# A change to a kernel

A Trainium2 kernel in raw Bass. Each change is traced through the code before it is run; then its result is given, and at the end why.

## The inputs

From the reference program:

~~~python
kernel_name = 'mk_audio_tower_d1_tok_audfeat512_r4_48f5ca'
~~~

The reference program's inputs, by name, type and shape:

~~~text
x: float32 [4, 32, 750]
L0_tok_W_ve: float32 [128, 32]
L0_tok_b_ve: float32 [128]
L0_tok_W_lin: float32 [128, 128]
L0_tok_b_lin: float32 [128]
L0_attn_basis: float32 [128, 128]
L0_attn_shared_q_w: float32 [128, 128]
L0_attn_shared_k_w: float32 [128, 128]
L0_attn_v_coeffs: float32 [128, 128]
L0_attn_o_coeffs: float32 [128, 128]
L0_attn_decay_logits: float32 [4]
L0_attn_out_scale: float32 []
L0_ffn_W1: float32 [128, 128]
L0_ffn_b1: float32 [128]
L0_ffn_W2: float32 [128, 128]
L0_ffn_b2: float32 [128]
~~~

## The kernel

This version passes the check below. Parts that the changes do not touch are left out, as marked.

~~~python
from contextlib import ExitStack
import concourse.bass as bass
from concourse import mybir
F32 = mybir.dt.float32
F32R = mybir.dt.float32r
ALU = mybir.AluOpType
ACT = mybir.ActivationFunctionType
B, CH, T = 4, 32, 750
D = 128
H, HD = 4, 32
C = 125
NC = T // C
W4 = B * C
STK = 3 * CH + 2
ALPHA = 0.1
EPS_LN = 1e-5
EPS_L2 = 1e-12
NBUF = 3
assert NC * C == T and B * CH == 128 and H * HD == D
def build(nc, x, W_ve, b_ve, W_lin, b_lin, basis, wq, wk, v_coeffs, o_coeffs, logits, out_scale,
          W1, b1, W2, b2, out):
    with ExitStack() as ctx:
        def sb(name, shape, dt=F32):
            return ctx.enter_context(nc.sbuf_tensor(name, shape, dt))
        def sem(name):
            return ctx.enter_context(nc.semaphore(name))
        IC = sb("ident_and_centring", [D, 2, D])
# ... lines 28 to 31 left out
        w_lin = sb("w_lin", [D, D])
        ve_raw = sb("ve_raw", [D, CH + 1])
        VE = sb("ve_stack", [D, STK])
        BL = sb("b_lin_stack", [D, STK])
# ... lines 36 to 46 left out
        proj_T = sb("proj_T", [D, 3, STK])
        proj_rep = sb("proj_rep", [D, 3, B, CH])
        basis_ct = sb("basis_ct", [D, STK])
        tr4 = sb("tr4", [D, 4, D])
# ... lines 51 to 53 left out
        w_stk = sb("w_stk", [STK, 4 * D], F32R)
        Q0, K0, V0, H0 = 0, D, 2 * D, 3 * D
        gram = sb("gram", [D, 3, B, CH])
        gram_lin = sb("gram_lin", [D, 3])
        gram_c = sb("gram_c", [C, 3])
# ... lines 59 to 62 left out
        before = sb("before", [C, C])
# ... lines 64 to 72 left out
        last10 = sb("last10", [D, 1])
        s_lr = sb("s_lr", [D, T])
        s_rl = sb("s_rl", [D, T])
        z = sb("z", [D, T])
        z_hi = sb("z_hi", [D, T], F32R)
        z_lo = sb("z_lo", [D, T], F32R)
        z_stk = sb("z_stk", [STK, NC, B, C], F32R)
        quad = sb("quad", [D, 3, T])
        ss = sb("ss", [C, 3, NC * B])
# ... lines 82 to 88 left out
        def bufs(name, shape):
            return [sb(f"{name}{n}", shape) for n in range(NBUF)]
# ... lines 91 to 110 left out
        kv_ps = ctx.enter_context(nc.psum_tensor("kv_ps", [128, 1024], F32))
        hx_ps, qr_ps, kf_ps, f2_ps, s0_ps, s1_ps = (
            ctx.enter_context(nc.psum_tensor(n, [128, 512], F32))
            for n in ("hx_ps", "qr_ps", "kf_ps", "f2_ps", "s0_ps", "s1_ps"))
        st_ps, at_ps = kv_ps[:, 0:512], kv_ps[:, 512:1024]
        sc_ps = [s0_ps, s1_ps]
        gram3 = at_ps[:, 0:3 * STK].rearrange("p (a b) -> p a b", a=3)
        x_in, lin_in, ve_in, bl_in, qk_in, bas_in, vo_in, f_in, row_in, dec_in = (
            sem(n) for n in ("x_in", "lin_in", "ve_in", "bl_in", "qk_in", "bas_in", "vo_in", "f_in",
                             "row_in", "dec_in"))
        pool_c, pool_pw, dv_c = sem("pool_c"), sem("pool_pw"), sem("dv_c")
        ident_ok, centre_ok, bl0_ok, lo_ok, mask_ok, tril_ok, ones_ok = (
            sem(n) for n in ("ident_ok", "centre_ok", "bl0_ok", "lo_ok", "mask_ok", "tril_ok", "ones_ok"))
        b1_in, osc_in, dec_u = sem("b1_in"), sem("osc_in"), sem("dec_u")
        one_ok, before_ok, table_ok, keypow_ps = (sem(n) for n in ("one_ok", "before_ok", "table_ok", "keypow_ps"))
        exp_ok, dec_ok, pow_ok, dmask_ok, keypow_ok, half_ok = (
            sem(n) for n in ("exp_ok", "dec_ok", "pow_ok", "dmask_ok", "keypow_ok", "half_ok"))
        ve_ok = sem("ve_ok")
        linT_ps, linT_ok, hrep_ps, projT_ps, projT_ok, qkrep_ps, qkT_ps, qkT_ok = (
            sem(n) for n in ("linT_ps", "linT_ok", "hrep_ps", "projT_ps", "projT_ok", "qkrep_ps",
                             "qkT_ps", "qkT_ok"))
        bct_ps, bct_ok, tr4_ps, tr4_ok, w2T_ps, w2T_ok, vo_ps, oT_ok = (
            sem(n) for n in ("bct_ps", "bct_ok", "tr4_ps", "tr4_ok", "w2T_ps", "w2T_ok", "vo_ps", "oT_ok"))
        rep_ok, kz_ok, whi_h, whi_qk, whi_v = (sem(n) for n in ("rep_ok", "kz_ok", "whi_h", "whi_qk", "whi_v"))
        whi_ok, wstk_ok = sem("whi_ok"), sem("wstk_ok")
        gram_ps, gramc_ps, gram_ok, gramc_ok = (
            sem(n) for n in ("gram_ps", "gramc_ps", "gram_ok", "gramc_ok"))
        z_ok, zhi_ok, zlo_ok, zstk_v, zstk_d, zstk_a, zone_ok = (
            sem(n) for n in ("z_ok", "zhi_ok", "zlo_ok", "zstk_v", "zstk_d", "zstk_a", "zone_ok"))
        quad_ps, quad_ok, ss_ps, ss_ok, pw_ok, scale_ok, stat_v = (
            sem(n) for n in ("quad_ps", "quad_ok", "ss_ps", "ss_ok", "pw_ok", "scale_ok", "stat_v"))
        (qkT_s, qT_ok, kT_ok, kv_s, kd_ok, vs_ok, h_s, h_ok, score_s, prob_ok, qd_ok, rT_s, rT_ok, st_s, st_ok,
         stm_ok, at_s, h2_ok, bn_ok, mv_ok, ve2_ok, rstd2_ok, xn_ok, xT_s, xT_ok, f1_s, gT_ok, h2b_ok, f2_s,
         y_ok) = (
            sem(n) for n in ("qkT_s", "qT_ok", "kT_ok", "kv_s", "kd_ok", "vs_ok", "h_s", "h_ok", "score_s",
                             "prob_ok", "qd_ok", "rT_s", "rT_ok", "st_s", "st_ok", "stm_ok", "at_s", "h2_ok",
                             "bn_ok", "mv_ok", "ve2_ok", "rstd2_ok", "xn_ok", "xT_s", "xT_ok", "f1_s", "gT_ok",
                             "h2b_ok", "f2_s", "y_ok"))
        out_ok = [sem(f"out_ok{n}") for n in range(NBUF)]
        GROUPS = [(NC - 1, NC), (0, NC - 1)]
        MID = 3 * C
        QUADS = [[(a, T - C, T, qr_ps, a * C) for a in range(3)],
                 [(0, 0, MID, kf_ps, 0), (1, 0, MID, f2_ps, 0), (2, 0, MID, s0_ps, 0),
                  (0, MID, T - C, s1_ps, 0), (1, MID, T - C, s1_ps, T - C - MID), (2, MID, T - C, kf_ps, 0)]]
        def span(whole, halves, part):
            return (whole, 0, B) if part is None else (halves[part], part * B // 2, (part + 1) * B // 2)
        def out_bank(i, b):
            return st_ps if i == NC - 1 and b >= B // 2 else at_ps
        def batches(part):
            return (0, B) if part is None else (part * B // 2, (part + 1) * B // 2)
        block = ctx.enter_context(nc.Block())
        @block.sync
        def _(sp):
            sp.dma_start(xt[:, :], x.rearrange("b c t -> (b c) t")).then_inc(x_in, 16)
            sp.dma_start(ve_raw[:, 0:CH], W_ve).then_inc(ve_in, 16)
            sp.dma_start(ve_raw[:, CH:CH + 1], b_ve.unsqueeze(1)).then_inc(ve_in, 16)
            sp.dma_start(wqk[:, 0:D], wq).then_inc(qk_in, 16)
            sp.dma_start(wqk[:, D:2 * D], wk).then_inc(qk_in, 16)
            sp.dma_start(w_basis[:, :], basis).then_inc(bas_in, 16)
            sp.dma_start(w_vc[:, :], v_coeffs).then_inc(vo_in, 16)
            sp.dma_start(w_oc[:, :], o_coeffs).then_inc(vo_in, 16)
            sp.dma_start(w_1[:, :], W1).then_inc(f_in, 16)
            sp.dma_start(w_2[:, :], W2).then_inc(f_in, 16)
            for part, src in enumerate((z_hi, z_lo, z_hi)):
                sp.wait_ge((zhi_ok, zlo_ok, zhi_ok)[part], 2)
                for b in range(B):
                    sp.dma_start(z_stk[part * CH:(part + 1) * CH, 0:NC - 1, b, :].bitcast(F32),
                                 src[CH * b:CH * b + CH, 0:(NC - 1) * C].bitcast(F32)
                                 .rearrange("p (c t) -> p c t", t=C)).then_inc(zstk_d, 16)
            for i in range(NC - 1):
                c = NC - 1 - i
                sp.wait_ge(y_ok, i + 1)
                sp.dma_start(out[:, c * C:(c + 1) * C, :].rearrange("b t f -> t b f"),
                             y[i % NBUF][:, :, :]).then_inc(out_ok[i % NBUF], 16)
            for part, b0 in enumerate((0, B // 2)):
                sp.wait_ge(y_ok, NC + part)
                sp.dma_start(out[b0:b0 + B // 2, 0:C, :].rearrange("b t f -> t b f"),
                             y[(NC - 1) % NBUF][:, b0:b0 + B // 2, :]).then_inc(out_ok[(NC - 1) % NBUF], 16)
            for n in range(NBUF):
                sp.wait_ge(out_ok[n], 16 * (NC // NBUF + (n == (NC - 1) % NBUF)))
        @block.gpsimd
        def _(pool):
# ... lines 193 to 197 left out
            pool.wait_ge(ident_ok, 1)
            pool.memset(z_stk[3 * CH:STK, NC - 1, :, :].bitcast(F32), 1.0).then_inc(zone_ok, 1)
            pool.dma_start(lg_row[:, :], logits.unsqueeze(0).broadcast_to([C, H])).then_inc(dec_in, 16)
            pool.dma_start(lg_col[:, :], logits.unsqueeze(1).unsqueeze(2).broadcast_to([H, HD, 1]))\
# ... lines 202 to 211 left out
                               base=0, pattern=[[-HD, H], [0, HD]], channel_multiplier=1).then_inc(pool_c, 1)
            pool.wait_ge(pool_c, 4)
            pool.affine_select(out=block_mask[:, :, :], in_=block_mask[:, :, :], compare_op=ALU.is_ge, fill=0.0,
                               base=HD - 1, pattern=[[HD, H], [0, HD]], channel_multiplier=-1)\
                .then_inc(mask_ok, 1)
            pool.dma_start(osc[:, :], out_scale.unsqueeze(0).broadcast_to([D, 1])).then_inc(osc_in, 16)
            pool.dma_start(b1_col[:, :], b1.unsqueeze(1)).then_inc(b1_in, 16)
            pool.wait_ge(f_in, 32)
            for w in (w_1, w_2):
                pool.affine_select(out=w[:, :], in_=w[:, :], compare_op=ALU.is_ge, fill=0.0, base=0,
                                   pattern=[[-1, D]], channel_multiplier=1).then_inc(tril_ok, 1)
            pool.dma_start(b2_row[:, :], b2.unsqueeze(0).broadcast_to([C, D])).then_inc(row_in, 16)
            pool.wait_ge(mask_ok, 1)
            pool.tensor_copy(ones_blk[:, 1, :], block_mask[:, :, 0]).then_inc(ones_ok, 1)
            pool.tensor_scalar(ones_blk[:, 0, :], block_mask[:, :, 0], 1.0 / D, None, ALU.mult)\
                .then_inc(ones_ok, 1)
            pool.memset(minus_half[:, :], -0.5).then_inc(half_ok, 1)
            pool.wait_ge(ones_ok, 2)
            pool.wait_ge(half_ok, 1)
            pool.memset(z_stk[3 * CH:STK, 0:NC - 1, :, :].bitcast(F32), 1.0).then_inc(zone_ok, 1)
            pool.wait_ge(zone_ok, 2)
            pool.memset(kT[1][:, :, :, :], 0.0).then_inc(kz_ok, 1)
            def distance(i):
                n = i % NBUF
                pool.wait_ge(qT_ok, i + 1)
                pool.wait_ge(pow_ok, 1)
                if i > NBUF:
                    pool.wait_ge(rT_s, i - NBUF + 1)
                pool.tensor_tensor(q_dec[n][:, :, :], qT[n][:, :, :],
                                   qry_pow.unsqueeze(1).broadcast_to([D, B, C]), ALU.mult).then_inc(qd_ok, 1)
            def mask_state(i):
                n = i % NBUF
                pool.wait_ge(st_ok, i + 1)
                if i >= NBUF:
                    pool.wait_ge(rT_s, i - NBUF + 2)
                pool.tensor_tensor(state_m[n][:, :, :], state[n][:, :, :],
                                   block_mask[:, :, :].rearrange("p h d -> p (h d)").unsqueeze(1)
                                   .broadcast_to([D, B, D]), ALU.mult).then_inc(stm_ok, 1)
            def rsqrt(i, part=None):
                n, (b0, b1) = i % NBUF, batches(part)
                pool.wait_ge(mv_ok, B * i + b1)
                pool.tensor_scalar(ve2[n][:, b0:b1], mv[n][:, b0:b1, 1], EPS_LN, None, ALU.add).then_inc(ve2_ok, 1)
                pool.wait_ge(ve2_ok, i + 1 + (part or 0))
                pool.tensor_tensor(rstd2[n][:, b0:b1], ve2[n][:, b0:b1], minus_half[:, b0:b1], ALU.pow)\
                    .then_inc(rstd2_ok, 1)
            def add_b2(i, part=None):
                n, (b0, b1) = i % NBUF, batches(part)
                pool.wait_ge(row_in, 16)
                if i >= NBUF:
                    pool.wait_ge(y_ok, i - NBUF + 1)
                pool.tensor_tensor(h2_b[n][:, b0:b1, :], h2[n][:, b0:b1, :],
                                   b2_row[:, :].unsqueeze(1).broadcast_to([C, b1 - b0, D]), ALU.add)\
                    .then_inc(h2b_ok, 1)
            for i in range(NC - 1):
# ... lines 266 to 268 left out
                add_b2(i)
            for part in range(2):
                rsqrt(NC - 1, part)
            for part in range(2):
                add_b2(NC - 1, part)
        @block.scalar
        def _(act):
            act.dma_start(w_lin[:, :], W_lin).then_inc(lin_in, 16)
            act.dma_start(b_lin_col[:, 0:1], b_lin.unsqueeze(1)).then_inc(bl_in, 16)
            act.wait_ge(dv_c, 1)
            act.activation(table_in[:, :], xd[:, 0:1], ACT.Exp).then_inc(table_ok, 1)
            act.wait_ge(linT_ps, 1)
            act.activation(lin_T[:, :], kv_ps[:, 0:2 * D], ACT.Copy).then_inc(linT_ok, 1)
            act.wait_ge(projT_ps, 1)
            act.activation(proj_T[:, 0, :], hx_ps[:, 0:STK], ACT.Copy).then_inc(projT_ok, 1)
            act.wait_ge(hrep_ps, 1)
            act.activation(w_hi[:, H0:H0 + D], s1_ps[0:STK, 0:D], ACT.Copy).then_inc(whi_h, 1)
            act.wait_ge(qkrep_ps, 1)
            act.activation(w_hi[:, Q0:V0], qr_ps[0:STK, 0:2 * D], ACT.Copy).then_inc(whi_qk, 1)
            def q_out(i):
                act.wait_ge(qkT_s, 2 * i + 1)
                if i >= NBUF:
                    act.wait_ge(qd_ok, i - NBUF)
                    act.wait_ge(score_s, H * (i - NBUF + 1))
                act.activation(qT[i % NBUF][:, :, :].rearrange("p b t -> p (b t)"), qr_ps[:, 0:W4], ACT.Copy)\
                    .then_inc(qT_ok, 1)
            def k_out(i, heads=range(H)):
                act.wait_ge(qkT_s, 2 * i + 2)
                if i < 2:
                    act.wait_ge(kz_ok, i + 1)
                else:
                    act.wait_ge(score_s, H * (i - 1))
                for h in heads:
                    rows = slice(h * HD, (h + 1) * HD)
                    act.activation(kT[i % 2][rows, h, :, :].rearrange("p b t -> p (b t)"), kf_ps[rows, 0:W4],
                                   ACT.Copy).then_inc(kT_ok, 1)
            def h_out(i):
                act.wait_ge(h_s, i + 1)
                if i >= NBUF:
                    act.wait_ge(h2_ok, B * (i - NBUF + 1))
                act.activation(h_tok[i % NBUF][:, :, :].rearrange("p b f -> p (b f)"), hx_ps[0:C, :], ACT.Copy)\
                    .then_inc(h_ok, 1)
            def r_out(i):
                act.wait_ge(rT_s, i + 1)
                if i >= NBUF:
                    act.wait_ge(at_s, i - NBUF + 1)
                act.activation(rT[i % NBUF][:, :, :].rearrange("p b t -> p (b t)"), qr_ps[:, 0:W4], ACT.Copy)\
                    .then_inc(rT_ok, 1)
            def ffn_in(i, part=None):
                n, (ps, b0, b1) = i % NBUF, span(hx_ps, (hx_ps, s0_ps), part)
                act.wait_ge(xT_s, i + 1 + (part or 0))
                if i >= NBUF:
                    act.wait_ge(f1_s, i - NBUF + 1)
                act.activation(xT[n][:, b0:b1, :].rearrange("p b t -> p (b t)"), ps[:, b0 * C:b1 * C], ACT.Copy)\
                    .then_inc(xT_ok, 1)
            def ffn_gelu(i, part=None):
                n, (ps, b0, b1) = i % NBUF, span(f2_ps, (f2_ps, s1_ps), part)
                act.wait_ge(f1_s, i + 1 + (part or 0))
                if i == 0:
                    act.wait_ge(b1_in, 16)
                if i >= NBUF:
                    act.wait_ge(f2_s, i - NBUF + 1)
                act.activation(gT[n][:, b0:b1, :].rearrange("p b t -> p (b t)"), ps[:, b0 * C:b1 * C], ACT.Gelu,
                               bias=b1_col[:, 0:1]).then_inc(gT_ok, 1)
            def roots(group):
                c0, c1 = GROUPS[group]
                act.wait_ge(ss_ok, 3 * (group + 1))
                act.activation(nrm[:, :, c0 * B:c1 * B], ss[:, :, c0 * B:c1 * B], ACT.Sqrt).then_inc(pw_ok, 1)
            act.wait_ge(bct_ps, 1)
            act.activation(basis_ct[:, :], f2_ps[:, 0:STK], ACT.Copy).then_inc(bct_ok, 1)
            act.wait_ge(zhi_ok, 1)
            for b in range(B):
                act.activation(z_stk[2 * CH:3 * CH, NC - 1, b, :],
                               z_hi[CH * b:CH * b + CH, (NC - 1) * C:T].bitcast(F32), ACT.Copy)\
                    .then_inc(zstk_a, 1)
            act.wait_ge(dec_in, 32)
            act.activation(dec_row[:, 0, :], lg_row[:, :], ACT.Exp, scale=-1.0).then_inc(exp_ok, 1)
            act.activation(dec_col[:, 0:1], lg_col[:, :], ACT.Exp, scale=-1.0).then_inc(exp_ok, 1)
            q_out(0)
            k_out(0, range(0, H // 2))
            act.wait_ge(tr4_ps, 1)
            act.activation(tr4[:, :, :].rearrange("p a b -> p (a b)"), st_ps, ACT.Copy)\
                .then_inc(tr4_ok, 1)
            act.wait_ge(vo_ps, 1)
            act.activation(w_hi[:, V0:H0], f2_ps[0:STK, 0:D], ACT.Copy).then_inc(whi_v, 1)
            h_out(0)
            act.wait_ge(vo_ps, 2)
            act.wait_ge(w2T_ps, 1)
            act.wait_ge(osc_in, 16)
            act.activation(o_T[:, :], kv_ps[:, 0:D], ACT.Copy, scale=osc[:, 0:1]).then_inc(oT_ok, 1)
            act.activation(w2_T[:, :], kv_ps[:, D:2 * D], ACT.Copy).then_inc(w2T_ok, 1)
            k_out(0, range(H // 2, H))
            roots(0)
            r_out(0)
            q_out(1)
            k_out(1)
            roots(1)
            h_out(1)
            act.activation(table_in[:, :], xd[:, 0:1], ACT.Gelu).then_inc(table_ok, 1)
            for i in range(1, NC):
                r_out(i)
                if i < NC - 1:
                    q_out(i + 1)
                    k_out(i + 1, [0])
                ffn_in(i - 1)
                if i < NC - 1:
                    k_out(i + 1, [1, 2])
                ffn_gelu(i - 1)
                if i < NC - 1:
                    k_out(i + 1, [3])
                    h_out(i + 1)
            for half in range(2):
                ffn_in(NC - 1, half)
                ffn_gelu(NC - 1, half)
        @block.vector
        def _(dve):
            dve.memset(xd[:, 0:1], 0.0).then_inc(dv_c, 1)
            dve.memset(lo_rows[:, :], 0.0).then_inc(lo_ok, 1)
            dve.wait_ge(lo_ok, 1)
            dve.memset(lo_rows[2 * CH:3 * CH, :], -1.0).then_inc(lo_ok, 1)
            dve.memset(keep[:, :], 1.0 - ALPHA).then_inc(dv_c, 1)
            dve.memset(first_one[:, 1:C + 1], 0.0).then_inc(one_ok, 1)
            dve.memset(first_one[:, 0:1], 1.0).then_inc(one_ok, 1)
            dve.wait_ge(ident_ok, 1)
            dve.tensor_scalar(centre, ident, -1.0 / D, None, ALU.add).then_inc(centre_ok, 1)
            dve.tensor_scalar(lo_rows[3 * CH:STK, :], ident[3 * CH:STK, STK - 1:STK], -1.0, None, ALU.mult)\
                .then_inc(lo_ok, 1)
            dve.wait_ge(x_in, 16)
            dve.tensor_tensor(xd[:, 1:T], xt[:, 1:T], xt[:, 0:T - 1], ALU.subtract).then_inc(dv_c, 1)
            dve.wait_ge(ve_in, 32)
            dve.tensor_scalar(VE[:, 0:3 * CH].rearrange("p (a c) -> p a c", a=3),
                              ve_raw[:, 0:CH].unsqueeze(1).broadcast_to([D, 3, CH]), 0.5 * ALPHA, None,
                              ALU.mult).then_inc(ve_ok, 1)
            dve.tensor_copy(VE[:, 3 * CH:STK], ve_raw[:, CH:CH + 1].broadcast_to([D, 2])).then_inc(ve_ok, 1)
            dve.wait_ge(bl_in, 16)
            dve.wait_ge(bl0_ok, 1)
            dve.tensor_copy(BL[:, 3 * CH:STK], b_lin_col[:, 0:1].broadcast_to([D, 2])).then_inc(bl0_ok, 1)
            dve.wait_ge(dv_c, 3)
            dve.tensor_scalar(last10[:, :], xd[:, T - 1:T], 1.0 / ALPHA, None, ALU.mult).then_inc(dv_c, 1)
            dve.tensor_tensor_scan(s_lr[:, :], keep[:, :], xd[:, :], 0.0, ALU.mult, ALU.add).then_inc(dv_c, 1)
            dve.wait_ge(dv_c, 4)
            dve.tensor_tensor_scan(s_rl[:, ::-1], keep[:, :], xd[:, ::-1], last10[:, 0:1], ALU.mult,
                                   ALU.add).then_inc(dv_c, 1)
            dve.wait_ge(dv_c, 6)
            def split_z(t0, t1, k):
                dve.wait_ge(z_ok, k)
                dve.tensor_copy(z_hi[:, t0:t1], z[:, t0:t1]).then_inc(zhi_ok, 1)
                dve.wait_ge(zhi_ok, k)
                dve.tensor_tensor(z_lo[:, t0:t1], z[:, t0:t1], z_hi[:, t0:t1].bitcast(F32), ALU.subtract)\
                    .then_inc(zlo_ok, 1)
            dve.tensor_tensor(z[:, T - C:T], s_lr[:, T - C:T], s_rl[:, T - C:T], ALU.add).then_inc(z_ok, 1)
            split_z(T - C, T, 1)
            for part, src in ((0, z_hi), (1, z_lo)):
                dve.wait_ge((zhi_ok, zlo_ok)[part], 1)
                for b in range(B):
                    dve.tensor_copy(z_stk[part * CH:(part + 1) * CH, NC - 1, b, :],
                                    src[CH * b:CH * b + CH, (NC - 1) * C:T].bitcast(F32)).then_inc(zstk_v, 1)
            def stack_w(ps, c0, c1, hi_ok):
                dve.wait_ge(hi_ok, 1)
                dve.scalar_tensor_tensor(out=w_stk[:, c0:c1], in0=w_hi[:, c0:c1].bitcast(F32),
                                         scalar=lo_rows[:, 0:1], in1=ps, op0=ALU.mult, op1=ALU.add)\
                    .then_inc(wstk_ok, 1)
            dve.wait_ge(lo_ok, 3)
            stack_w(qr_ps[0:STK, 0:2 * D], Q0, V0, whi_qk)
            stack_w(s1_ps[0:STK, 0:D], H0, H0 + D, whi_h)
            dve.wait_ge(qkT_ps, 1)
            dve.tensor_copy(proj_T[:, 1:3, :].rearrange("p a b -> p (a b)"), at_ps[:, 0:2 * STK])\
                .then_inc(qkT_ok, 1)
            dve.wait_ge(qkT_ok, 1)
            dve.wait_ge(projT_ok, 1)
            dve.tensor_copy(proj_rep[:, :, :, :], proj_T[:, :, 0:CH].unsqueeze(2).broadcast_to([D, 3, B, CH]))\
                .then_inc(rep_ok, 1)
            dve.wait_ge(exp_ok, 2)
            dve.tensor_scalar(dec_row[:, 1, :], dec_row[:, 0, :], 1.0, None, ALU.add).then_inc(dec_u, 1)
            dve.tensor_scalar(dec_col[:, 1:2], dec_col[:, 0:1], 1.0, None, ALU.add).then_inc(dec_u, 1)
            dve.wait_ge(dec_u, 2)
            dve.reciprocal(dec_row[:, 2, :], dec_row[:, 1, :]).then_inc(dec_ok, 1)
            dve.reciprocal(dec_col[:, 2:3], dec_col[:, 1:2]).then_inc(dec_ok, 1)
            dve.wait_ge(dec_ok, 2)
            dve.wait_ge(before_ok, 1)
            dve.wait_ge(one_ok, 2)
            for h in range(H):
                ins = dve.tensor_tensor_scan(dmask[:, h, ::-1], dec_row[:, 2, h:h + 1].broadcast_to([C, C]),
                                             before[:, ::-1], 0.0, ALU.mult, ALU.add)
            ins.then_inc(dmask_ok, 1)
            dve.tensor_tensor_scan(powers[:, :], dec_col[:, 2:3].broadcast_to([D, C + 1]), first_one[:, :],
                                   0.0, ALU.mult, ALU.add).then_inc(pow_ok, 1)
            dve.tensor_tensor(z[:, 0:T - C], s_lr[:, 0:T - C], s_rl[:, 0:T - C], ALU.add).then_inc(z_ok, 1)
            split_z(0, T - C, 2)
            stack_w(f2_ps[0:STK, 0:D], V0, H0, whi_v)
            dve.wait_ge(gram_ps, 1)
            dve.wait_ge(mask_ok, 1)
            for a in range(3):
                dve.tensor_tensor(gram[:, a, :, :], gram3[:, a, 0:CH].unsqueeze(1).broadcast_to([D, B, CH]),
                                  block_mask[:, :, :], ALU.mult).then_inc(gram_ok, 1)
            dve.tensor_scalar(gram_lin[:, :], gram3[:, :, 3 * CH], 2.0, None, ALU.mult).then_inc(gram_ok, 1)
            dve.tensor_scalar(gram_c[:, 0:1], at_ps[0:C, 3 * STK:3 * STK + 1], 1.0 / D, EPS_LN, ALU.mult, ALU.add)\
                .then_inc(gram_ok, 1)
            dve.tensor_copy(gram_c[:, 1:3], at_ps[0:C, 3 * STK + 1:3 * STK + 3]).then_inc(gram_ok, 1)
            def quads(group):
                for k, (a, t0, t1, bank, col) in enumerate(QUADS[group]):
                    dve.wait_ge(quad_ps, 3 if group == 0 else (4, 5, 6, 8, 8, 9)[k])
                    dve.scalar_tensor_tensor(out=quad[:, a, t0:t1], in0=bank[:, col:col + t1 - t0],
                                             scalar=gram_lin[:, a:a + 1], in1=z[:, t0:t1], op0=ALU.add,
                                             op1=ALU.mult).then_inc(quad_ok, 1)
            def sums(group):
                c0, c1 = GROUPS[group]
                dve.wait_ge(ss_ps, group + 1)
                for a in range(3):
                    dve.tensor_scalar(ss[:, a, c0 * B:c1 * B], (hx_ps, f2_ps)[group][0:C, (a * NC + c0) * B:(a * NC + c1) * B],
                                      gram_c[:, a:a + 1], EPS_LN if a == 0 else 0.0, ALU.add, ALU.max)\
                        .then_inc(ss_ok, 1)
            def scales(group):
                k, cols = 5 * group, slice(GROUPS[group][0] * B, GROUPS[group][1] * B)
                dve.wait_ge(pw_ok, group + 1)
                dve.reciprocal(rstd[:, cols], nrm[:, 0, cols]).then_inc(stat_v, 1)
                dve.wait_ge(stat_v, k + 1)
                rb = rstd[:, cols].unsqueeze(1).broadcast_to([C, 2, cols.stop - cols.start])
                dve.tensor_tensor(nrm2[:, :, cols], nrm[:, 1:3, cols], rb, ALU.mult).then_inc(stat_v, 1)
                dve.wait_ge(stat_v, k + 2)
                dve.tensor_scalar(nrm2[:, :, cols], nrm2[:, :, cols], EPS_L2, None, ALU.max).then_inc(stat_v, 1)
                dve.wait_ge(stat_v, k + 3)
                dve.reciprocal(rec[:, :, cols], nrm2[:, :, cols]).then_inc(stat_v, 1)
                dve.wait_ge(stat_v, k + 4)
                dve.tensor_tensor(sc_qk[:, :, cols], rec[:, :, cols], rb, ALU.mult).then_inc(stat_v, 1)
                dve.wait_ge(stat_v, k + 5)
                dve.tensor_tensor(sc_v[:, cols], sc_qk[:, 1, cols], rstd[:, cols], ALU.mult).then_inc(scale_ok, 1)
            kv = kv_ps[0:C, :].rearrange("p (b f) -> p b f", b=B)
            def probs(i, h):
                if h == 0 and i == 0:
                    dve.wait_ge(dmask_ok, 1)
                if h == 0 and i >= 2:
                    dve.wait_ge(rT_s, i - 1)
                dve.wait_ge(score_s, H * i + h + 1)
                dve.tensor_tensor(prob[i % 2][:, h, :, :],
                                  sc_ps[h % 2][0:C, 0:W4].rearrange("p (b t) -> p b t", b=B),
                                  dmask[:, h, :].unsqueeze(1).broadcast_to([C, B, C]), ALU.mult)\
                    .then_inc(prob_ok, 1)
            def keys(i):
                n = i % NBUF
                dve.wait_ge(kv_s, 2 * i + 2)
                if i == 0:
                    dve.wait_ge(keypow_ok, 1)
                if i >= NBUF:
                    dve.wait_ge(st_s, i - NBUF + 1)
                dve.tensor_tensor(k_dec[n][:, :, :], kv[:, :, 0:D],
                                  key_pow[:, :].unsqueeze(1).broadcast_to([C, B, D]), ALU.mult).then_inc(kd_ok, 1)
            def values(i):
                n, c = i % NBUF, NC - 1 - i
                dve.wait_ge(kv_s, 2 * i + 2)
                dve.wait_ge(scale_ok, 1 if i == 0 else 2)
                if i >= NBUF:
                    dve.wait_ge(rT_s, i - NBUF + 1)
                dve.tensor_tensor(v_sc[n][:, :, :], kv[:, :, D:2 * D],
                                  sc_v[:, c * B:c * B + B].unsqueeze(2)
                                  .broadcast_to([C, B, D]), ALU.mult).then_inc(vs_ok, 1)
            def carry_on(i):
# ... lines 526 to 531 left out
                else:
                    dve.wait_ge(st_ok, i)
                    dve.wait_ge(pow_ok, 1)
                    dve.scalar_tensor_tensor(
                        out=new, in0=state[(i - 1) % NBUF][:, :, :].rearrange("p b f -> p (b f)"),
                        scalar=chunk_pow, in1=st_ps, op0=ALU.mult, op1=ALU.add).then_inc(st_ok, 1)
            def last_sum(i, part=None):
                n, (ps, b0, b1) = i % NBUF, span(hx_ps, (kf_ps, qr_ps), part)
                dve.wait_ge(f2_s, i + 1 + (part or 0))
                dve.wait_ge(h2b_ok, i + 1 + (part or 0))
                if i >= NBUF:
                    dve.wait_ge(out_ok[n], 16 * (i // NBUF))
                dve.tensor_tensor(y[n][:, b0:b1, :], ps[0:C, b0 * D:b1 * D].rearrange("p (b f) -> p b f", f=D),
                                  h2_b[n][:, b0:b1, :], ALU.add).then_inc(y_ok, 1)
            def residual(i, part=None):
                n, c, (b0, b1) = i % NBUF, NC - 1 - i, batches(part)
                dve.wait_ge(at_s, i + 1 + (part or 0))
                dve.wait_ge(h_ok, i + 1)
                if i >= NBUF:
                    dve.wait_ge(h2b_ok, i - NBUF + 1)
                for b in range(b0, b1):
                    at = c * B + b
                    dve.scalar_tensor_tensor(out=h2[n][:, b, :], in0=out_bank(i, b)[0:C, b * D:(b + 1) * D],
                                             scalar=sc_qk[:, 0, at:at + 1],
                                             in1=h_tok[n][:, b, :], op0=ALU.mult, op1=ALU.add)\
                        .then_inc(h2_ok, 1)
            def statistics(i, part=None):
                n, (b0, b1) = i % NBUF, batches(part)
                for b in range(b0, b1):
                    dve.wait_ge(h2_ok, B * i + b + 1)
                    dve.bn_stats(bn6[n][:, b, :], h2[n][:, b, :]).then_inc(bn_ok, 1)
                for b in range(b0, b1):
                    dve.wait_ge(bn_ok, B * i + b + 1)
                    dve.bn_aggr(mv[n][:, b, :], bn6[n][:, b, :]).then_inc(mv_ok, 1)
            def normed(i, part=None):
                n, (b0, b1) = i % NBUF, batches(part)
                dve.wait_ge(rstd2_ok, i + 1 + (part or 0))
                if i >= NBUF:
                    dve.wait_ge(xT_s, i - NBUF + 1)
                for b in range(b0, b1):
                    dve.tensor_scalar(xn[n][:, b, :], h2[n][:, b, :], mv[n][:, b, 0:1], rstd2[n][:, b:b + 1],
                                      ALU.subtract, ALU.mult).then_inc(xn_ok, 1)
            probs(0, 0)
            probs(0, 1)
            dve.wait_ge(keypow_ps, 1)
            dve.tensor_copy(key_pow[:, :], f2_ps[0:C, 0:D]).then_inc(keypow_ok, 1)
            quads(0)
            probs(0, 2)
            sums(0)
            probs(0, 3)
            keys(0)
            scales(0)
            values(0)
            quads(1)
            carry_on(0)
            residual(0)
            for i in range(1, NC):
                probs(i, 0)
                statistics(i - 1)
                if i == 1:
                    sums(1)
                else:
                    last_sum(i - 2)
                probs(i, 1)
                probs(i, 2)
                if i == 1:
                    scales(1)
                values(i)
                probs(i, 3)
                if i < NC - 1:
                    keys(i)
                normed(i - 1)
                if i < NC - 1:
                    carry_on(i)
                    residual(i)
            for part in range(2):
                residual(NC - 1, part)
                statistics(NC - 1, part)
            last_sum(NC - 2)
            for part in range(2):
                normed(NC - 1, part)
            for part in range(2):
                last_sum(NC - 1, part)
        @block.tensor
        def _(pe):
# ... lines 617 to 631 left out
            pe.wait_ge(bas_in, 16)
            pe.matmul(f2_ps[:, 0:STK], w_basis[:, :], proj_T[:, 0, :], start=True, stop=True)\
                .then_inc(bct_ps, 1)
            pe.matmul(at_ps[:, 0:STK], wqk[:, 0:D], proj_T[:, 0, :], start=True, stop=True)
            pe.matmul(at_ps[:, STK:2 * STK], wqk[:, D:2 * D], proj_T[:, 0, :], start=True, stop=True)\
                .then_inc(qkT_ps, 1)
            def forms():
                pe.wait_ge(rep_ok, 1)
                for a in range(3):
                    pe.matmul(at_ps[:, a * STK:(a + 1) * STK], proj_rep[:, a, :, :].rearrange("p b c -> p (b c)"),
                              proj_T[:, a, :], start=True, stop=True)
                for a in range(3):
                    ins = pe.matmul(at_ps[0:C, 3 * STK + a:3 * STK + a + 1],
                                    proj_T[:, a, 3 * CH:3 * CH + 1].broadcast_to([D, C]),
                                    proj_T[:, a, 3 * CH:3 * CH + 1], start=True, stop=True)
                ins.then_inc(gram_ps, 1)
            def quads(group):
                if group == 0:
                    pe.wait_ge(gram_ok, 6)
                    pe.wait_ge(qT_ok, 1)
                for k, (a, t0, t1, bank, col) in enumerate(QUADS[group]):
                    if group == 1:
                        for other, value in (((kT_ok, H),), ((keypow_ok, 1),), ((prob_ok, 3),), ((prob_ok, 4),), (),
                                             ((quad_ok, 4),))[k]:
                            pe.wait_ge(other, value)
                    pe.matmul(bank[:, col:col + t1 - t0], gram[:, a, :, :].rearrange("p b c -> p (b c)"),
                              z[:, t0:t1], start=True, stop=True).then_inc(quad_ps, 1)
            def sums(group, forms=range(3)):
                if group == 0:
                    pe.wait_ge(ones_ok, 2)
                    pe.wait_ge(h_ok, 1)
                pe.wait_ge(quad_ok, (3, 9)[group])
                for a in forms:
                    for c in range(*GROUPS[group]):
                        at = (a * NC + c) * B
                        ins = pe.matmul((hx_ps, f2_ps)[group][0:C, at:at + B], quad[:, a, c * C:(c + 1) * C],
                                        ones_blk[:, min(a, 1), :], start=True, stop=True)
                if 2 in forms:
                    ins.then_inc(ss_ps, 1)
            def project_q(i):
                if i > 0:
                    pe.wait_ge(rT_ok, i)
                pe.matmul(qr_ps[:, 0:W4], w_stk[:, Q0:Q0 + D],
                          z_stk[:, NC - 1 - i, :, :].rearrange("p b t -> p (b t)"),
                          start=True, stop=True).then_inc(qkT_s, 1)
            def project_k(i):
                if i == 1:
                    pe.wait_ge(quad_ok, 9)
                if i > 1:
                    pe.wait_ge(kT_ok, H * i)
                pe.matmul(kf_ps[:, 0:W4], w_stk[:, K0:K0 + D],
                          z_stk[:, NC - 1 - i, :, :].rearrange("p b t -> p (b t)"),
                          start=True, stop=True).then_inc(qkT_s, 1)
            def project_kv(i):
                c = NC - 1 - i
                if i == 0:
                    pe.wait_ge(oT_ok, 1)
                    pe.wait_ge(w2T_ok, 1)
                    pe.wait_ge(wstk_ok, 3)
                else:
                    pe.wait_ge(st_ok, i)
                for b in range(B):
                    if b == 2 and i == 0:
                        pe.wait_ge(gram_ok, 6)
                    if b == 2 and i > 0:
                        pe.wait_ge(h2_ok, B * i)
                    ins = pe.matmul(kv_ps[0:C, b * 2 * D:(b + 1) * 2 * D], z_stk[:, c, b, :],
                                    w_stk[:, K0:K0 + 2 * D], start=True, stop=True)
                    if b % 2:
                        ins.then_inc(kv_s, 1)
            def project_h(i):
                c = NC - 1 - i
                if i == 1:
                    pe.wait_ge(ss_ok, 3)
                if i > 1:
                    pe.wait_ge(y_ok, i - 1)
                for b in range(B):
                    ins = pe.matmul(hx_ps[0:C, b * D:(b + 1) * D], z_stk[:, c, b, :],
                                    w_stk[:, H0:H0 + D], start=True, stop=True)
                ins.then_inc(h_s, 1)
            def score(i, h):
                if h == 0:
                    pe.wait_ge(qT_ok, i + 1)
                pe.wait_ge(kT_ok, H * i + h + 1)
                if H * i + h >= 2:
                    pe.wait_ge(prob_ok, H * i + h - 1)
                for b in range(B):
                    ins = pe.matmul(sc_ps[h % 2][0:C, b * C:(b + 1) * C], kT[i % 2][:, h, b, :],
                                    qT[i % NBUF][:, b, :], start=True, stop=True)
                ins.then_inc(score_s, 1)
            def recall(i):
                pe.wait_ge(qd_ok, i)
                pe.wait_ge(stm_ok, i)
                for b in range(B):
                    pe.matmul(qr_ps[:, b * C:(b + 1) * C], state_m[(i - 1) % NBUF][:, b, :],
                              q_dec[i % NBUF][:, b, :], start=(b == 0), stop=False, skip_group_check=True)
            def retrieve(i):
                n = i % NBUF
                pe.wait_ge(vs_ok, i + 1)
                for b in range(B):
                    if b == 0:
                        pe.wait_ge(prob_ok, H * (i + 1))
                    for h in range(H):
                        cols = slice(h * HD, (h + 1) * HD)
                        ins = pe.matmul(qr_ps[cols, b * C:(b + 1) * C], v_sc[n][:, b, cols],
                                        prob[i % 2][:, h, b, :], start=(i == 0 and b == 0),
                                        stop=(b == B - 1), skip_group_check=True)
                ins.then_inc(rT_s, 1)
            def carry(i):
                n = i % NBUF
                pe.wait_ge(kd_ok, i + 1)
                pe.wait_ge(vs_ok, i + 1)
                for b in range(B):
                    ins = pe.matmul(st_ps[:, b * D:(b + 1) * D], k_dec[n][:, b, :], v_sc[n][:, b, :],
                                    start=True, stop=True)
                ins.then_inc(st_s, 1)
            def attention_out(i):
                n = i % NBUF
                pe.wait_ge(rT_ok, i + 1)
                for b in range(B):
                    ps = out_bank(i, b)
                    ins = pe.matmul(ps[0:C, b * D:(b + 1) * D], rT[n][:, b, :], o_T[:, :],
                                    start=True, stop=True)
                    if b == B - 1 or (i == NC - 1 and b == B // 2 - 1):
                        ins.then_inc(at_s, 1)
            def ffn_turn(i, part=None):
                n, (ps, b0, b1) = i % NBUF, span(hx_ps, (hx_ps, s0_ps), part)
                if part is None:
                    pe.wait_ge(h_ok, i + 2)
                elif part == 0:
                    pe.wait_ge(y_ok, i)
                for b in range(b0, b1):
                    pe.wait_ge(xn_ok, B * i + b + 1)
                    ins = pe.transpose(ps[:, b * C:(b + 1) * C], xn[n][:, b, :], ident[0:C, 0:C])
                ins.then_inc(xT_s, 1)
            def ffn_1(i, part=None):
                n, (ps, b0, b1) = i % NBUF, span(f2_ps, (f2_ps, s1_ps), part)
                pe.wait_ge(xT_ok, i + 1 + (part or 0))
                if i == 0:
                    pe.wait_ge(ss_ok, 6)
                pe.matmul(ps[:, b0 * C:b1 * C], tr4[:, 3, :], xT[n][:, b0:b1, :].rearrange("p b t -> p (b t)"),
                          start=True, stop=True).then_inc(f1_s, 1)
            def ffn_2(i, part=None):
                n, (ps, b0, b1) = i % NBUF, span(hx_ps, (kf_ps, qr_ps), part)
                pe.wait_ge(gT_ok, i + 1 + (part or 0))
                for b in range(b0, b1):
                    ins = pe.matmul(ps[0:C, b * D:(b + 1) * D], gT[n][:, b, :], w2_T[:, :],
                                    start=True, stop=True)
                ins.then_inc(f2_s, 1)
            pe.wait_ge(wstk_ok, 1)
            pe.wait_ge(zone_ok, 1)
            pe.wait_ge(zstk_v, 2 * B)
            pe.wait_ge(zstk_a, B)
            project_q(0)
            project_k(0)
            pe.wait_ge(wstk_ok, 2)
            project_h(0)
            pe.wait_ge(vo_in, 32)
            pe.wait_ge(tril_ok, 2)
            for j, w in enumerate((w_vc, w_oc, w_basis, w_1)):
                ins = pe.transpose(st_ps[:, j * D:(j + 1) * D], w[:, :], ident)
            ins.then_inc(tr4_ps, 1)
            forms()
            score(0, 0)
            pe.wait_ge(tr4_ok, 1)
            pe.wait_ge(bct_ok, 1)
            pe.matmul(f2_ps[0:STK, 0:D], basis_ct[:, :], tr4[:, 0, :], start=True, stop=True)\
                .then_inc(vo_ps, 1)
            pe.matmul(kv_ps[:, 0:D], tr4[:, 1, :], tr4[:, 2, :], start=True, stop=True).then_inc(vo_ps, 1)
            pe.transpose(kv_ps[:, D:2 * D], w_2[:, :], ident).then_inc(w2T_ps, 1)
            score(0, 1)
            pe.wait_ge(pow_ok, 1)
            pe.wait_ge(wstk_ok, 3)
            pe.transpose(f2_ps[0:C, 0:D], powers[:, 0:C], ident).then_inc(keypow_ps, 1)
            project_kv(0)
            quads(0)
            score(0, 2)
            sums(0)
            score(0, 3)
            quads(1)
            retrieve(0)
            carry(0)
            pe.wait_ge(zone_ok, 2)
            pe.wait_ge(zstk_d, 16 * 3 * B)
            project_q(1)
            project_k(1)
            attention_out(0)
            sums(1, [0])
            score(1, 0)
            for i in range(1, NC):
                if i == 1:
                    sums(1, [1])
                score(i, 1)
                if i == 1:
                    sums(1, [2])
                project_kv(i)
                score(i, 2)
                project_h(i)
                score(i, 3)
                recall(i)
                retrieve(i)
                if i < NC - 1:
                    carry(i)
                    project_q(i + 1)
                    project_k(i + 1)
                ffn_turn(i - 1)
                attention_out(i)
                ffn_1(i - 1)
                if i < NC - 1:
                    score(i + 1, 0)
                ffn_2(i - 1)
            for part in range(2):
# ... lines 844 to 848 left out
_INS = ['x', 'L0_tok_W_ve', 'L0_tok_b_ve', 'L0_tok_W_lin', 'L0_tok_b_lin', 'L0_attn_basis',
        'L0_attn_shared_q_w', 'L0_attn_shared_k_w', 'L0_attn_v_coeffs', 'L0_attn_o_coeffs',
        'L0_attn_decay_logits', 'L0_attn_out_scale', 'L0_ffn_W1', 'L0_ffn_b1', 'L0_ffn_W2', 'L0_ffn_b2']
def kernel(**inputs):
# ... lines 853 to 858 left out
    for name in _INS:
# ... lines 860 to 863 left out
        args.append(nc.dram_tensor(f"in_{name}_dram", a.shape, _mybir.dt.from_np(a.dtype), kind="ExternalInput").ap())
    args.append(nc.dram_tensor("out_dram", (B, T, D), _mybir.dt.from_np(_np.dtype("float32")),
# ... lines 866 to 870 left out
~~~

## The check

Each version is built for the chip and then run in the instruction-level simulator with its race detector on. The run must end, and the outputs must be finite and agree with the reference within bounds. A version can fail by a data race, a semaphore race, a deadlock, NaN or inf, wrong values, a read of memory that it has not written, or a refusal by the build. The simulator fills memory that was never written with NaN and refuses most reads of bytes that still belong to an earlier tile.

## Change 1, to the kernel above

~~~diff
--- before.py
+++ after.py
@@ -226,8 +226,11 @@
             pool.tensor_scalar(ones_blk[:, 0, :], block_mask[:, :, 0], 1.0 / D, None, ALU.mult)\
                 .then_inc(ones_ok, 1)
             pool.memset(minus_half[:, :], -0.5).then_inc(half_ok, 1)
+            pool.wait_ge(dv_c, 6)
+            pool.tensor_tensor(z[:, 0:T - C], s_lr[:, 0:T - C], s_rl[:, 0:T - C], ALU.add).then_inc(z_ok, 1)
             pool.wait_ge(ones_ok, 2)
             pool.wait_ge(half_ok, 1)
+            pool.wait_ge(z_ok, 2)
             pool.memset(z_stk[3 * CH:STK, 0:NC - 1, :, :].bitcast(F32), 1.0).then_inc(zone_ok, 1)
             pool.wait_ge(zone_ok, 2)
             pool.memset(kT[1][:, :, :, :], 0.0).then_inc(kz_ok, 1)
@@ -283,6 +286,11 @@
             act.activation(proj_T[:, 0, :], hx_ps[:, 0:STK], ACT.Copy).then_inc(projT_ok, 1)
             act.wait_ge(hrep_ps, 1)
             act.activation(w_hi[:, H0:H0 + D], s1_ps[0:STK, 0:D], ACT.Copy).then_inc(whi_h, 1)
+            act.wait_ge(zhi_ok, 1)
+            for b in range(B):
+                act.activation(z_stk[2 * CH:3 * CH, NC - 1, b, :],
+                               z_hi[CH * b:CH * b + CH, (NC - 1) * C:T].bitcast(F32), ACT.Copy)\
+                    .then_inc(zstk_a, 1)
             act.wait_ge(qkrep_ps, 1)
             act.activation(w_hi[:, Q0:V0], qr_ps[0:STK, 0:2 * D], ACT.Copy).then_inc(whi_qk, 1)
             def q_out(i):
@@ -336,11 +344,6 @@
                 act.activation(nrm[:, :, c0 * B:c1 * B], ss[:, :, c0 * B:c1 * B], ACT.Sqrt).then_inc(pw_ok, 1)
             act.wait_ge(bct_ps, 1)
             act.activation(basis_ct[:, :], f2_ps[:, 0:STK], ACT.Copy).then_inc(bct_ok, 1)
-            act.wait_ge(zhi_ok, 1)
-            for b in range(B):
-                act.activation(z_stk[2 * CH:3 * CH, NC - 1, b, :],
-                               z_hi[CH * b:CH * b + CH, (NC - 1) * C:T].bitcast(F32), ACT.Copy)\
-                    .then_inc(zstk_a, 1)
             act.wait_ge(dec_in, 32)
             act.activation(dec_row[:, 0, :], lg_row[:, :], ACT.Exp, scale=-1.0).then_inc(exp_ok, 1)
             act.activation(dec_col[:, 0:1], lg_col[:, :], ACT.Exp, scale=-1.0).then_inc(exp_ok, 1)
@@ -349,6 +352,8 @@
             act.wait_ge(tr4_ps, 1)
             act.activation(tr4[:, :, :].rearrange("p a b -> p (a b)"), st_ps, ACT.Copy)\
                 .then_inc(tr4_ok, 1)
+            act.wait_ge(z_ok, 2)
+            act.activation(z_hi[:, 0:T - C], z[:, 0:T - C], ACT.Copy).then_inc(zhi_ok, 1)
             act.wait_ge(vo_ps, 1)
             act.activation(w_hi[:, V0:H0], f2_ps[0:STK, 0:D], ACT.Copy).then_inc(whi_v, 1)
             h_out(0)
@@ -369,13 +374,12 @@
                 r_out(i)
                 if i < NC - 1:
                     q_out(i + 1)
-                    k_out(i + 1, [0])
                 ffn_in(i - 1)
                 if i < NC - 1:
-                    k_out(i + 1, [1, 2])
+                    k_out(i + 1, [0, 1])
                 ffn_gelu(i - 1)
                 if i < NC - 1:
-                    k_out(i + 1, [3])
+                    k_out(i + 1, [2, 3])
                     h_out(i + 1)
             for half in range(2):
                 ffn_in(NC - 1, half)
@@ -410,14 +414,14 @@
             dve.tensor_tensor_scan(s_rl[:, ::-1], keep[:, :], xd[:, ::-1], last10[:, 0:1], ALU.mult,
                                    ALU.add).then_inc(dv_c, 1)
             dve.wait_ge(dv_c, 6)
-            def split_z(t0, t1, k):
-                dve.wait_ge(z_ok, k)
-                dve.tensor_copy(z_hi[:, t0:t1], z[:, t0:t1]).then_inc(zhi_ok, 1)
+            def low_half(t0, t1, k):
                 dve.wait_ge(zhi_ok, k)
                 dve.tensor_tensor(z_lo[:, t0:t1], z[:, t0:t1], z_hi[:, t0:t1].bitcast(F32), ALU.subtract)\
                     .then_inc(zlo_ok, 1)
             dve.tensor_tensor(z[:, T - C:T], s_lr[:, T - C:T], s_rl[:, T - C:T], ALU.add).then_inc(z_ok, 1)
-            split_z(T - C, T, 1)
+            dve.wait_ge(z_ok, 1)
+            dve.tensor_copy(z_hi[:, T - C:T], z[:, T - C:T]).then_inc(zhi_ok, 1)
+            low_half(T - C, T, 1)
             for part, src in ((0, z_hi), (1, z_lo)):
                 dve.wait_ge((zhi_ok, zlo_ok)[part], 1)
                 for b in range(B):
@@ -453,9 +457,6 @@
             ins.then_inc(dmask_ok, 1)
             dve.tensor_tensor_scan(powers[:, :], dec_col[:, 2:3].broadcast_to([D, C + 1]), first_one[:, :],
                                    0.0, ALU.mult, ALU.add).then_inc(pow_ok, 1)
-            dve.tensor_tensor(z[:, 0:T - C], s_lr[:, 0:T - C], s_rl[:, 0:T - C], ALU.add).then_inc(z_ok, 1)
-            split_z(0, T - C, 2)
-            stack_w(f2_ps[0:STK, 0:D], V0, H0, whi_v)
             dve.wait_ge(gram_ps, 1)
             dve.wait_ge(mask_ok, 1)
             for a in range(3):
@@ -465,6 +466,7 @@
             dve.tensor_scalar(gram_c[:, 0:1], at_ps[0:C, 3 * STK:3 * STK + 1], 1.0 / D, EPS_LN, ALU.mult, ALU.add)\
                 .then_inc(gram_ok, 1)
             dve.tensor_copy(gram_c[:, 1:3], at_ps[0:C, 3 * STK + 1:3 * STK + 3]).then_inc(gram_ok, 1)
+            stack_w(f2_ps[0:STK, 0:D], V0, H0, whi_v)
             def quads(group):
                 for k, (a, t0, t1, bank, col) in enumerate(QUADS[group]):
                     dve.wait_ge(quad_ps, 3 if group == 0 else (4, 5, 6, 8, 8, 9)[k])
@@ -575,6 +577,7 @@
             probs(0, 1)
             dve.wait_ge(keypow_ps, 1)
             dve.tensor_copy(key_pow[:, :], f2_ps[0:C, 0:D]).then_inc(keypow_ok, 1)
+            low_half(0, T - C, 2)
             quads(0)
             probs(0, 2)
             sums(0)
@@ -593,9 +596,9 @@
                 else:
                     last_sum(i - 2)
                 probs(i, 1)
-                probs(i, 2)
                 if i == 1:
                     scales(1)
+                probs(i, 2)
                 values(i)
                 probs(i, 3)
                 if i < NC - 1:
@@ -792,13 +795,13 @@
                 ins = pe.transpose(st_ps[:, j * D:(j + 1) * D], w[:, :], ident)
             ins.then_inc(tr4_ps, 1)
             forms()
-            score(0, 0)
             pe.wait_ge(tr4_ok, 1)
             pe.wait_ge(bct_ok, 1)
             pe.matmul(f2_ps[0:STK, 0:D], basis_ct[:, :], tr4[:, 0, :], start=True, stop=True)\
                 .then_inc(vo_ps, 1)
             pe.matmul(kv_ps[:, 0:D], tr4[:, 1, :], tr4[:, 2, :], start=True, stop=True).then_inc(vo_ps, 1)
             pe.transpose(kv_ps[:, D:2 * D], w_2[:, :], ident).then_inc(w2T_ps, 1)
+            score(0, 0)
             score(0, 1)
             pe.wait_ge(pow_ok, 1)
             pe.wait_ge(wstk_ok, 3)
@@ -818,12 +821,9 @@
             attention_out(0)
             sums(1, [0])
             score(1, 0)
+            sums(1, [1, 2])
             for i in range(1, NC):
-                if i == 1:
-                    sums(1, [1])
                 score(i, 1)
-                if i == 1:
-                    sums(1, [2])
                 project_kv(i)
                 score(i, 2)
                 project_h(i)
~~~

### Trace

1. Hunks in the diff's order:
- gpsimd: adds `pool.wait_ge(dv_c, 6)`, the add into `z[:, 0:T - C]` with `z_ok`, and `pool.wait_ge(z_ok, 2)`.
- scalar: the `z_stk` third-part copies (`zstk_a`, after `zhi_ok` 1) move ahead of the `whi_qk` copy.
- scalar: `z_hi[:, 0:T - C]` is written after `z_ok` 2, incrementing `zhi_ok`.
- scalar: `k_out` heads are regrouped from [0], [1,2], [3] to [0,1], [2,3].
- vector: `split_z` becomes `low_half` plus an inline copy for the tail.
- vector: the bulk z add and split go; `stack_w(f2_ps...)` moves after the gram lines; `low_half(0, T - C, 2)` follows `key_pow`.
- vector: `scales(1)` precedes `probs(1, 2)`.
- tensor: `score(0, 0)` moves after the `w2T` transpose; `sums(1, [1, 2])` moves ahead of the loop.

2. Operands of the Pool add. `z`, `s_lr` and `s_rl` are F32 SBUF tensors; the Pool touches no PSUM here. T - C = 625 columns are written; the tail 625:750 stays with the vector engine. `dv_c` counts xd memset 1, `keep` 2, `xd` subtract 3, `last10` 4, `s_lr` 5, `s_rl` 6. Six is reached only when all have been counted, so both scan results are complete for the Pool's reads.

3. Who increments `z_ok`? Before the change both increments sat on the vector queue. Now there are two producers:
- vector: `dve.tensor_tensor(z[:, T - C:T], ...).then_inc(z_ok, 1)`, issued after `dve.wait_ge(dv_c, 6)`.
- gpsimd: `pool.tensor_tensor(z[:, 0:T - C], ...).then_inc(z_ok, 1)`, issued after `pool.wait_ge(dv_c, 6)`.

Both are released by the same value, `dv_c` = 6. Question: is the Pool's increment held until after the vector one? The printed Pool lines before it wait on `ident_ok`, `pool_c`, `f_in`, `mask_ok` and `dv_c`. None of these is raised by the tail add or anything after it. Lines 193 to 197 and 202 to 211 are left out; the Pool's printed waits give no edge from the tail add.

4. Which waits look at `z_ok`? Three.
- `dve.wait_ge(z_ok, 1)` before `dve.tensor_copy(z_hi[:, T - C:T], z[:, T - C:T])`.
- `pool.wait_ge(z_ok, 2)` before the `z_stk` memset.
- `act.wait_ge(z_ok, 2)` before the bulk `z_hi` copy.

The waits for 2 need both increments and are sound. The wait for 1 is meant for the tail add, but 0 to 1 can be either the tail add or the Pool add. If the Pool add finishes first, the value is 1 while the tail add may still be in flight, and the copy of `z[:, T - C:T]` is released.

5. Does queue order on the vector engine rescue that copy? The Trainium skill's VectorE page says that the per-op DRAIN does not make a same-engine read-after-write safe. So the wait is the only ordering for this read, and it can be met by the wrong increment. By length, the tail add has 125 elements and the Pool add 625 at a slower rate, so the intended increment normally wins in time. That is timing, not an ordering: the wait can still be met by two unordered increments from two engines.

6. Does `zhi_ok` have the same mixed-producer fault? It is now raised by the vector tail copy and by the ACT bulk copy. On ACT, `act.wait_ge(zhi_ok, 1)` before the `zstk_a` copies comes earlier in the queue than the bulk copy. That wait passes on the first increment, which at that time can only be the vector one, so ACT's increment always comes second. `low_half(..., 1)`, the SP waits for 2 and `low_half(0, T - C, 2)` are therefore unambiguous.

7. Readers of the bulk of z. ACT waits for `z_ok` 2. PE `quads(1)` waits for `kT_ok` H = 4; heads 2 and 3 of `k_out(0)` come after ACT's `z_ok` wait, so the edge exists. Vector `low_half` and `quads(1)` come after `zhi_ok` 2, which ACT raises after `z_ok` 2. `zlo_ok` has one producer, the vector engine, so SP's wait for 2 is met by both halves.

8. Scalar front moves. `zhi_ok` 1 comes from the vector engine before it waits for `whi_qk`, so placing the `zstk_a` copies ahead of `whi_qk` makes no cycle. The added `act.wait_ge(z_ok, 2)` needs the Pool add, whose printed waits need only DMAs, early Pool work and `dv_c`; none needs ACT's later work.

9. `stack_w` for V now follows the gram work. Gram needs `gram_ps` from `forms()`, which PE issues before waiting for `wstk_ok` 3. `whi_v` needs `vo_ps` 1, which comes after `tr4_ok`. PE's `powers` transpose, which overwrites `f2_ps`, still waits for `wstk_ok` 3, so the V read is finished first. `wstk_ok` remains in order on one engine.

10. `score(0, 0)` and `score(0, 1)` need `kT_ok` 1 and 2, given by `k_out(0, range(0, 2))` before ACT waits for `tr4_ps`. They write `s0_ps` and `s1_ps`; `probs(0, 0)` and `probs(0, 1)` read them later. The delay breaks nothing.

11. `k_out` regrouping, at i = 1: ACT does `r_out(1)`, `q_out(2)`, `ffn_in(0)`, heads 0 and 1, gelu, heads 2 and 3. PE issues `ffn_turn(0)`, `attention_out(1)`, `ffn_1(0)` and then `score(2, 0)`, so `xT_s` and `f1_s` arrive without needing the later heads. At i = 4 the same order holds; at i = NC - 1 = 5 the `k_out` calls are skipped.

12. `sums(1, [1, 2])` waits for `quad_ok` 9 (already reached by `sums(1, [0])`) and raises `ss_ps` to 2 earlier. ACT's `roots(1)` needs `ss_ok` 6, from vector `sums(1)`. `scales(1)` needs `pw_ok` 2, which follows, and does not depend on `probs(1, 2)`. No cycle forms.

13. Weighing. The moves on ACT, vector and PE keep their edges and no deadlock appears. The one fault is `dve.wait_ge(z_ok, 1)`, which the Pool's unordered increment can meet as well as the tail add's. The loose read of the z tail is its consequence, so a data race is the second candidate. Values probably stay right on the usual timing, and a detector working from orderings should report the semaphore first. The forecast is a semaphore race on `z_ok`.

Verdict before the run: it fails with a semaphore race (chance of passing: 8 in 100).

### Result

The version failed with a semaphore race.

~~~text
SemaphoreRace: DVE (I-410) waits for semaphore $161 z_ok >= 1, which can be met by DVE (I-408) (incremented it to 1) and also by Pool (I-129) (incremented it to 2): on hardware the wait may pass after either.
~~~

## Trying a fix

Step 4 found it: I-408 is the tail add, I-410 the z_hi tail copy waiting for z_ok >= 1, and I-129 the Pool add. The repair must order Pool's increment after DVE's; a Pool wait for z_ok 1 does this and keeps one count for both halves.

~~~diff
--- before.py
+++ after.py
@@ -228,4 +228,5 @@
             pool.memset(minus_half[:, :], -0.5).then_inc(half_ok, 1)
             pool.wait_ge(dv_c, 6)
+            pool.wait_ge(z_ok, 1)
             pool.tensor_tensor(z[:, 0:T - C], s_lr[:, 0:T - C], s_rl[:, 0:T - C], ALU.add).then_inc(z_ok, 1)
             pool.wait_ge(ones_ok, 2)
~~~

With no Pool increment possible before its new wait, only the tail add can make z_ok 1, and the value 2 always follows. The tail add precedes every printed DVE wait for later Pool work, so no printed cycle appears; bl0_ok, likely raised in a left-out line, should come earlier. What remains is a fault hidden by the first: the ACT rounding of z_hi, or the moved reads of z, though their semaphore edges hold. Chance of passing: 90 in 100.

The patched version passed the check.

The pass confirms that ordering the Pool add after the tail add clears the race and makes no cycle; the patched version was not run on a chip. It cures the fault with more order than the data needs: the adds write disjoint columns and no longer overlap. So the repair need not order Pool's increment after DVE's, as the try says it must: a semaphore of its own for the Pool add, with the Pool and ACT waits moved to it, would remove the second source and leave the adds unordered. That `bl0_ok` comes earlier rests on a left-out line.

## Why change 1 failed

A wait for a count is safe when each increment it did not count is ordered after the wait or after the increments it counted; the message applies this rule. Before the change both adds stood on the vector queue, the bulk one behind `split_z(T - C, T, 1)`, so the wait for 1 had one source.

A chip is exposed too: if the Pool finishes first, the copy may read tail columns still being written.

The trace in hindsight. The forecast was right. Steps 3 to 5 decided it, and they hold. Step 3 leaves the Pool lines 193 to 197 and 202 to 211 unread; the message shows that they hold no ordering that covers this wait. Step 6, that `zhi_ok` is unambiguous, is borne out by the patched version, which passed with `zhi_ok` still raised by both engines. The data race that step 13 ranks second was not reported; the message gives only the semaphore race.

To carry over. When an instruction moves to another engine together with its increment, list every wait on that semaphore below the full count and check that each increment the wait does not count is ordered after the wait, or after the increments it counts.
